# A change to a kernel

A Trainium2 kernel in Tile. Each change is traced through the code before it is run; then its result is given, and at the end why.

## The inputs

The reference program's inputs, by name, type and shape:

~~~text
x: float32 [16, 128, 128]
ctx_1024: float32 [16, 77, 128]
fside_BxSxS2_0: float32 [16, 128, 77]
mask_BxSxS2_ik1: int32 [16, 128, 77]
mask_BxS2_bf0: bool [16, 77]
mask_BxS2_bk0: bool [16, 77]
g_xattn: float32 [4]
g_ffn: float32 [4]
L0_xattn_wq_k: float32 [128, 128]
L0_xattn_wq_b: float32 [128]
L0_xattn_wk_k: float32 [128, 128]
L0_xattn_wk_b: float32 [128]
L0_xattn_wv_k: float32 [128, 128]
L0_xattn_wv_b: float32 [128]
L0_xattn_wo_k: float32 [128, 128]
L0_xattn_wo_b: float32 [128]
L0_ffn_gate_w: float32 [8, 128]
L0_ffn_w1: float32 [8, 128, 128]
L0_ffn_w2: float32 [8, 128, 128]
L1_xattn_Wq: float32 [128, 128]
L1_xattn_bq: float32 [128]
L1_xattn_Wk: float32 [128, 128]
L1_xattn_bk: float32 [128]
L1_xattn_Wv: float32 [128, 128]
L1_xattn_bv: float32 [128]
L1_xattn_Wo: float32 [128, 128]
L1_xattn_bo: float32 [128]
L1_ffn_router_w: float32 [8, 128]
L1_ffn_router_b: float32 [8]
L1_ffn_w1: float32 [8, 128, 512]
L1_ffn_b1: float32 [8, 512]
L1_ffn_w2: float32 [8, 512, 128]
L1_ffn_b2: float32 [8, 128]
L1_ffn_gamma: float32 [128]
L1_ffn_beta: float32 [128]
L2_xattn_Wq: float32 [128, 1024]
L2_xattn_bq: float32 [1024]
L2_xattn_Wk: float32 [128, 1024]
L2_xattn_bk: float32 [1024]
L2_xattn_Wv: float32 [128, 1024]
L2_xattn_bv: float32 [1024]
L2_xattn_Wo: float32 [1024, 128]
L2_xattn_bo: float32 [128]
L2_ffn_w1: float32 [512, 128]
L2_ffn_b1: float32 [512]
L2_ffn_w2: float32 [128, 512]
L2_ffn_b2: float32 [128]
L3_xattn_ln_g: float32 [128]
L3_xattn_ln_b: float32 [128]
L3_xattn_Wq: float32 [128, 512]
L3_xattn_Wkv: float32 [128, 1024]
L3_xattn_Wo: float32 [512, 128]
L3_ffn_Wr: float32 [128, 8]
L3_ffn_W1: float32 [8, 128, 512]
L3_ffn_b1: float32 [8, 512]
L3_ffn_W2: float32 [8, 512, 128]
L3_ffn_b2: float32 [8, 128]
~~~

## The kernel

This version passes the check below. Parts that the changes do not touch are left out, as marked.

~~~python
import math
from contextlib import ExitStack
import numpy as np
import concourse.bass as bass
import concourse.tile as tile
from concourse import mybir
from concourse.masks import make_identity
from concourse._compat import with_exitstack
F32 = mybir.dt.float32
F16 = mybir.dt.float16
BF16 = mybir.dt.bfloat16
F8 = mybir.dt.float8e4
# ... lines 13 to 16 left out
AX = mybir.AxisListType
PSUM = bass.MemoryType.PSUM
P = 128
B = 16
D = 128
SK = 77
NG = 4
GB = B // NG
GT = GB * P
GK = GB * SK
E = 8
# ... lines 28 to 40 left out
def kernel_body(ctx: ExitStack, tc: tile.TileContext, io):
    nc = tc.nc
    keep = ctx.enter_context(tc.tile_pool(name="keep", bufs=1))
    lnp = ctx.enter_context(tc.tile_pool(name="lnp", bufs=1))
    sm = ctx.enter_context(tc.tile_pool(name="sm", bufs=4))
    ps = ctx.enter_context(tc.tile_pool(name="ps", bufs=2, space=PSUM))
    def load(name, shape, src, dtype=F32, pool=keep, eng=None, **kw):
        t = pool.tile(shape, dtype, name=name, **kw)
        (eng or nc.sync).dma_start(out=t, in_=src)
        return t
    x = []
    for g in range(NG):
        x.append(load(f"x{g}", [P, GB, D], io["x"][g * GB:(g + 1) * GB].rearrange("b s d -> s b d")))
    cols = load("cols", [P, NCOL], io["cols"], eng=nc.scalar)
    w01 = load("w01", [P, 8, D], io["w01"], eng=nc.scalar)
    ctxT = load("ctxT", [P, B * SK], io["ctxT"], eng=nc.scalar)
    rows = load("rows", [P, NROW], io["rows"].partition_broadcast(P), eng=nc.scalar)
    ident = keep.tile([P, P], F32, name="ident")
    make_identity(nc, ident)
# ... lines 60 to 78 left out
    qb = keep.tile([P, 10], F32, name="qb")
    S8, S64 = 1.0 / math.sqrt(8.0), 0.125
    nc.vector.tensor_scalar(qb[:, 0:1], cols[:, C_BQ0:C_BQ0 + 1], S8, None, op0=ALU.mult)
    nc.vector.tensor_scalar(qb[:, 1:2], cols[:, C_BQ1:C_BQ1 + 1], S8, None, op0=ALU.mult)
    nc.vector.tensor_scalar(qb[:, 2:10], cols[:, C_BQ2:C_BQ2 + 8], S64, None, op0=ALU.mult)
    def gated_row(name, at, gate):
        t = keep.tile([P, D], F32, name=name)
        nc.vector.tensor_scalar(t, rows[:, at:at + D], tg[:, gate:gate + 1], None, op0=ALU.mult)
# ... lines 87 to 90 left out
    def rstd_of(var):
        v = sm.tile([P, GB], F32, name="ln_v")
        nc.vector.tensor_scalar(v, var, EPS, None, op0=ALU.add)
        lg = sm.tile([P, GB], F32, name="ln_lg")
        nc.scalar.activation(lg, v, AF.Ln)
        r0 = sm.tile([P, GB], F32, name="ln_r0")
        nc.scalar.activation(r0, lg, AF.Exp, scale=-0.5)
        t = sm.tile([P, GB], F32, name="ln_t")
        nc.vector.tensor_tensor(t, v, r0, ALU.mult)
        nc.vector.tensor_tensor(t, t, r0, ALU.mult)
        nc.vector.tensor_scalar(t, t, -0.5, 1.5, op0=ALU.mult, op1=ALU.add)
        r = sm.tile([P, GB], F32, name="ln_r")
        nc.vector.tensor_tensor(r, r0, t, ALU.mult)
        return r
    def norm_steps(out, src):
        mem = {}
        def stats():
            mem["mv"] = sm.tile([P, GB, 2], F32, name="ln_mv")
            st = sm.tile([P, GB, 6], F32, name="ln_st")
            for i in range(GB):
                nc.vector.bn_stats(st[:, i, :], src()[:, i, :])
                nc.vector.bn_aggr(mem["mv"][:, i, :], st[:, i, :])
        def rstd():
            mem["r"] = rstd_of(mem["mv"][:, :, 1])
        def scaled():
            o = out()
            for i in range(GB):
                nc.vector.tensor_scalar(o[:, i, :], src()[:, i, :], mem["mv"][:, i, 0:1], mem["r"][:, i:i + 1],
                                        op0=ALU.subtract, op1=ALU.mult)
        return [stats, rstd, scaled]
    def transposed(src, affine=False):
        tp = ps.tile([P, GB, P], F32, tag="M", name="tp")
        for i in range(GB):
            nc.tensor.transpose(tp[:, i, :], src[:, i, :], ident)
        out = lnp.tile([P, GT], F32, tag="xT", name="xT", bufs=4)
        flat = tp.rearrange("p a b -> p (a b)")
        if affine:
            nc.vector.tensor_scalar(out, flat, cols[:, C_LNG:C_LNG + 1], cols[:, C_LNB:C_LNB + 1],
                                    op0=ALU.mult, op1=ALU.add)
        else:
            nc.scalar.copy(out, flat)
        return out
    def layer_norm_steps(mem, g, twice=False):
        def fresh():
            mem["xn"] = lnp.tile([P, GB, D], F32, tag="xn", name="xn", bufs=3)
            return mem["xn"]
        steps = norm_steps(fresh, lambda: x[g])
        if twice:
            first = {}
            def keep_first():
                first["xn"] = mem["xn"]
            more = norm_steps(fresh, lambda: first["xn"])
            steps = steps + [lambda: (keep_first(), more[0]())] + more[1:]
        return steps
    def layer_norm(g):
        mem = {}
# ... lines 147 to 158 stand in the diff
        def run(self):
# ... lines 160 to 207 stand in the diff
            piece = (rest.reshape(1).view(np.uint32) & np.uint32(0xFFFF0000)).view(np.float32)[0]
            pieces.append(float(piece))
            rest = np.float32(rest - piece)
        digit = wk.tile([P, 1], F32, name=f"{name}d", bufs=1)
        nc.gpsimd.memset(digit, 0.0)
        for r in range(0, P, apart):
            nc.gpsimd.memset(digit[r:r + 3], pieces[0])
            for n in (1, 2):
                nc.gpsimd.affine_select(out=digit[r:r + 3], in_=digit[r:r + 3], pattern=[[0, 1]],
                                        compare_op=ALU.is_gt, fill=pieces[n], base=n, channel_multiplier=-1)
        t = wk.tile([P, B, SK], BF16, name=name, bufs=1)
        nc.gpsimd.tensor_scalar(t.rearrange("p b k -> p (b k)"), mask, sub, digit, op0=ALU.subtract, op1=ALU.mult)
        return t
    def add_key_penalty(S, j, rows_of, pen, b):
        nc.tensor.matmul(S[:, j, 0:4 * SK], lhsT=ones16[rows_of],
                         rhs=pen[rows_of, b, :].unsqueeze(1).to_broadcast([rows_of.stop - rows_of.start, 4, SK]),
                         start=True, stop=False)
    def gate_bias(layer, g):
        nc.gpsimd.tensor_tensor(x[g], x[g], gbo[layer].unsqueeze(1).to_broadcast([P, GB, D]), ALU.add)
# ... lines 227 to 233 stand in the diff
        keys = ctxT[:, g * GK:(g + 1) * GK]
        mem = {}
        def queries():
            xT = transposed(mem["xn"])
            gate_bias(layer, g)
            q_ps = ps.tile([P, GT], F32, tag="M", name="q_ps")
            nc.tensor.matmul(q_ps, lhsT=w01[:, w, :], rhs=xT, start=True, stop=True)
            mem["q"] = wk.tile([P, GT], F32, tag="qs", name="qs")
            nc.scalar.activation(mem["q"], q_ps, AF.Identity, bias=qb[:, layer:layer + 1], scale=S8)
        def keys_of():
            k_ps = ps.tile([P, GK], F32, tag="M", name="k_ps")
            nc.tensor.matmul(k_ps, lhsT=w01[:, w + 1, :], rhs=keys, start=True, stop=True)
            kT = wk.tile([P, GK], F32, tag="ks", name="ks")
            nc.scalar.activation(kT, k_ps, AF.Identity, bias=cols[:, bk:bk + 1])
            mem["k"] = wk.tile([P, 4, GK], F32, tag="k", name="kx")
            nc.gpsimd.tensor_tensor(mem["k"], kT.unsqueeze(1).to_broadcast([P, 4, GK]),
                                    headmask.unsqueeze(2).to_broadcast([P, 4, GK]), ALU.mult)
        def values(i):
            v_ps = ps.tile([P, D], F32, tag="M", name="v_ps")
            nc.tensor.matmul(v_ps[:SK], lhsT=keys[:, i * SK:(i + 1) * SK], rhs=w01[:, w + 2, :], start=True, stop=True)
# ... lines 254 to 281 stand in the diff
            mem["rT", i] = wk.tile([16, P], F32, tag="rT", name="rT")
            nc.scalar.copy(mem["rT", i], r_ps[:16])
        def sums_spread(i):
            r_ps = ps.tile([P, P], F32, tag="M", name="r_ps")
# ... lines 286 to 326 stand in the diff
        c0 = 4 * half
        keys = ctxT[:, g * GK:(g + 1) * GK]
        own = {}
        def queries(c):
            if c == 0:
                own["q"] = wk.tile([P, 4, GT], F32, tag="q", name="q")
            q_ps = ps.tile([P, GT], F32, tag="M", name="q_ps")
            nc.tensor.matmul(q_ps, lhsT=wq[:, (c0 + c) * P:(c0 + c + 1) * P], rhs=mem["xT"], start=True, stop=True)
            if has_bias:
                nc.scalar.activation(own["q"][:, c, :], q_ps, AF.Identity, bias=qb[:, 2 + c0 + c:3 + c0 + c], scale=S64)
            else:
                nc.scalar.activation(own["q"][:, c, :], q_ps, AF.Copy, scale=S64)
        def keys_of(c):
            if c == 0:
                own["k"] = wk.tile([P, 4, GK], F32, tag="k", name="k")
            k_ps = ps.tile([P, GK], F32, tag="M", name="k_ps")
            nc.tensor.matmul(k_ps, lhsT=wkv[:, (c0 + c) * P:(c0 + c + 1) * P], rhs=keys, start=True, stop=True)
            if has_bias:
                nc.vector.tensor_scalar(own["k"][:, c, :], k_ps, cols[:, C_BK2 + c0 + c:C_BK2 + c0 + c + 1], None, op0=ALU.add)
            else:
                nc.vector.tensor_copy(own["k"][:, c, :], k_ps)
        def values(i):
            v_ps = ps.tile([P, 512], F32, tag="M", name="v_ps")
            at = width + half * 512
            nc.tensor.matmul(v_ps[:SK], lhsT=keys[:, i * SK:(i + 1) * SK], rhs=wkv[:, at:at + 512], start=True, stop=True)
            own["v", i] = wk.tile([P, 512], F32, tag="v", name="v", bufs=4)
            if has_bias:
                nc.vector.tensor_tensor(own["v", i][:SK], v_ps[:SK], rows[:SK, R_BV2 + half * 512:R_BV2 + half * 512 + 512],
# ... lines 355 to 361 stand in the diff
                    add_key_penalty(S, a, at, penalty, g * GB + i)
            for c in range(4):
                for a, at in enumerate(halves):
# ... lines 365 to 377 stand in the diff
            y = ps.tile([P, D], F32, tag="M", name="y")
            for c in range(4):
# ... lines 380 to 392 stand in the diff
        ex = pool.tile([P, B, E], F32, name="r_ex")
        nc.vector.tensor_tensor(ex, lg, mx.unsqueeze(2).to_broadcast([P, B, E]), ALU.subtract)
        nc.scalar.activation(ex, ex, AF.Exp)
        sums = pool.tile([P, B], F32, name="r_sums")
        nc.vector.tensor_reduce(sums, ex, axis=AX.X, op=ALU.add)
        rs = pool.tile([P, B], F32, name="r_rs")
        nc.vector.reciprocal(rs, sums)
        pr = pool.tile([P, B, E], F32, name="r_pr")
        nc.vector.tensor_tensor(pr, ex, rs.unsqueeze(2).to_broadcast([P, B, E]), ALU.mult)
        return pr
    early = ExitStack()
    f0w = early.enter_context(tc.tile_pool(name="f0w", bufs=1))
    with tc.tile_pool(name="a0", bufs=2) as wk, tc.manual_schedule():
        m0 = load("m0", [P, B, SK], io["mask0"].rearrange("b q k -> q b k"), dtype=I32, pool=wk, bufs=1)
        gp = load("gp", [P, B, SK], io["fside"].rearrange("b q k -> q b k"), pool=wk, bufs=1)
        gw0 = load("gw0", [P, E], io["gw0"], pool=f0w)
        w1 = load("w1_0", [P, E, P], io["w1_0"], pool=f0w)
        w2 = load("w2_0", [P, E, P], io["w2_0"], pool=f0w)
        m1 = load("m1", [P, B * SK], io["mask1"].bitcast(U8).partition_broadcast(P), dtype=U8)
        m3 = load("m3", [P, B * SK], io["mask3"].bitcast(U8).partition_broadcast(P), dtype=U8)
        vxs = []
        for n in range(GB):
            vxs.append(wk.tile([P, 4, 160], F32, name=f"vx{n}", bufs=1))
# ... lines 416 to 425 stand in the diff
            t = f0.tile(shape, dtype, name=name)
            nc.gpsimd.memset(t, 1.0)
            for pattern, op, base, cm in selects:
                nc.gpsimd.affine_select(out=t, in_=t, pattern=pattern, compare_op=op, fill=0.0, base=base,
                                        channel_multiplier=cm)
            return t
        earlier = ones_and("earlier", [P, E, E], F32, ([[1, E], [-1, E]], ALU.is_gt, 0, 0))
        above = ones_and("above", [P, P], BF16, ([[1, P]], ALU.is_gt, 0, -1))
# ... lines 434 to 438 left out
        lane = f0.tile([P, 1], I32, name="lane")
        nc.gpsimd.iota(lane, pattern=[[0, 1]], base=0, channel_multiplier=1)
        lane16 = f0.tile([P, 1], I32, name="lane16")
        nc.vector.tensor_scalar(lane16, lane, 15, None, op0=ALU.bitwise_and)
# ... lines 443 to 445 left out
        lg = ps.tile([P, B, E], F32, tag="M", name="lg")
        for g in range(NG):
            _, xT = layer_norm(g)
            xTs.append(xT)
            for i in range(GB):
                nc.tensor.matmul(lg[:, g * GB + i, :], lhsT=xT[:, i * P:(i + 1) * P], rhs=gw0, start=True, stop=True)
        pr = softmax8(lg, f0)
        wide = [P, B, E, E]
        p_other = pr.unsqueeze(2).to_broadcast(wide)
        p_own = pr.unsqueeze(3).to_broadcast(wide)
        before = f0.tile(wide, F32, name="before")
        tie = f0.tile(wide, F32, name="tie")
        nc.vector.tensor_tensor(tie, p_other, p_own, ALU.is_equal)
        nc.vector.tensor_tensor(tie, tie, earlier.unsqueeze(1).to_broadcast(wide), ALU.mult)
# ... lines 460 to 462 left out
        nc.vector.tensor_reduce(rank, before, axis=AX.X, op=ALU.add)
        nc.vector.tensor_tensor(before, before, p_other, ALU.mult)
        mass = f0.tile([P, B, E], F32, name="mass")
        nc.vector.tensor_reduce(mass, before, axis=AX.X, op=ALU.add)
# ... lines 467 to 469 left out
        R = f0.tile([P, B, E], F32, name="R")
        nc.vector.tensor_tensor(R, pr, rank, ALU.subtract)
        nc.vector.tensor_tensor(R, R, chosen, ALU.mult)
        nc.vector.tensor_scalar(chosen, chosen, 1.0, 1e9, op0=ALU.subtract, op1=ALU.mult)
        nc.vector.tensor_tensor(R, R, chosen, ALU.add)
        RB = f0.tile([P, B, P], F32, name="RB")
        for g in range(NG):
            rx = f0.tile([P, GB, E, 16], F32, name="rx", bufs=2)
            nc.vector.tensor_copy(rx, R[:, g * GB:(g + 1) * GB, :].unsqueeze(3).to_broadcast([P, GB, E, 16]))
            T = ps.tile([P, GB, P], F32, tag="T", name="T")
            for i in range(GB):
                nc.tensor.transpose(T[:, i, :], rx[:, i].rearrange("p e j -> p (e j)"), ident)
            nc.vector.tensor_copy(RB[:, g * GB:(g + 1) * GB, :], T)
        low = f0.tile([P, 1], F32, name="low0")
        nc.vector.memset(low, -16.0)
        for level in range(RLEV):
            step = 16.0 ** -level
            cut = sm.tile([P, 1], F32, name="cut")
            nc.vector.scalar_tensor_tensor(cut, offs, step, low, op0=ALU.mult, op1=ALU.add)
            hit = f0.tile([P, B * P], F32, name="hit")
            cnt = sm.tile([P, 1], F32, name="cnt")
            nc.vector.tensor_scalar(hit, RB.rearrange("p b t -> p (b t)"), cut, 0.0, op0=ALU.is_ge, op1=ALU.add,
                                    accum_out=cnt)
            full = sm.tile([P, 1], F32, name="full")
            nc.vector.tensor_scalar(full, cnt, float(CAP), None, op0=ALU.is_ge)
            k_ps = ps.tile([P, 1], F32, tag="M", name="k_ps")
            nc.tensor.matmul(k_ps, lhsT=block.rearrange("p e j -> p (e j)"), rhs=full, start=True, stop=True)
            new = f0.tile([P, 1], F32, name=f"low{level + 1}")
            nc.vector.scalar_tensor_tensor(new, k_ps, step, low, op0=ALU.mult, op1=ALU.add)
            low = new
        cutd = f0.tile([P, E], F32, name="cutd")
        nc.vector.tensor_scalar(cutd, first, low, None, op0=ALU.mult)
        c_ps = ps.tile([P, E], F32, tag="M", name="c_ps")
# ... lines 503 to 506 left out
        at = f0.tile([P, B, E], BF16, name="at")
        cb = cuts.unsqueeze(1).to_broadcast([P, B, E])
        nc.vector.tensor_tensor(over, R, cb, ALU.is_gt)
        nc.vector.tensor_tensor(at, R, cb, ALU.is_equal)
        o_ps = ps.tile([P, B, E], F32, tag="M", name="o_ps")
# ... lines 512 to 514 left out
        nc.vector.tensor_reduce(room, o_ps.rearrange("p b e -> p e b"), axis=AX.X, op=ALU.add)
        nc.vector.tensor_scalar(room, room, -1.0, float(CAP), op0=ALU.mult, op1=ALU.add)
        n_ps = ps.tile([P, B * E], F32, tag="M", name="n_ps")
# ... lines 518 to 522 left out
        nc.vector.tensor_tensor(fits, n_ps.rearrange("p (b e) -> p b e", e=E),
                                room.unsqueeze(1).to_broadcast([P, B, E]), ALU.is_lt)
        nc.vector.tensor_tensor(fits, fits, at, ALU.mult)
        nc.vector.tensor_tensor(fits, fits, over, ALU.add)
        sc = f0.tile([P, B, E], F32, name="sc")
        nc.vector.tensor_tensor(sc, fits, pr, ALU.mult)
        nc.vector.tensor_scalar(sc, sc, tg[:, 4:5], None, op0=ALU.mult)
        hT = {}
        for g in range(NG):
            for e in range(E):
                h_ps = ps.tile([P, GT], F32, tag=("M", "T")[e % 2], name="h_ps")
                nc.tensor.matmul(h_ps, lhsT=w1[:, e, :], rhs=xTs[g], start=True, stop=True)
                hT[g, e] = f0.tile([P, GT], F32, name=f"h0_{g}_{e}")
                nc.scalar.activation(hT[g, e], h_ps, AF.Gelu)
        for g in range(NG):
            for i in range(GB):
                t = g * GB + i
                for e0 in range(0, E, 4):
                    y = ps.tile([P, 4, D], F32, tag=("M", "T")[e0 // 4], name="y")
# ... lines 542 to 544 left out
                    for e in range(4):
                        nc.vector.scalar_tensor_tensor(x[g][:, i, :], y[:, e, :], sc[:, t, e0 + e:e0 + e + 1],
                                                       x[g][:, i, :], op0=ALU.mult, op1=ALU.add)
    early.close()
    late = ctx.enter_context(tc.tile_pool(name="late", bufs=1))
    w1f1 = load("w1f1", [P, 4 * P], io["w1f1"], pool=late)
    w2f1 = load("w2f1", [P, 4, D], io["w2f1"].rearrange("(c p) d -> p c d", p=P), pool=late)
    wq2 = load("wq2", [P, 1024], io["wq2"], pool=late)
    wkv2 = load("wkv2", [P, 2048], io["wkv2"], pool=late)
    wo2 = load("wo2", [P, 8, D], io["wo2"].rearrange("(c p) d -> p c d", p=P), pool=late)
    w1f2 = load("w1f2", [P, 4 * P], io["w1f2"], pool=late)
    w2f2 = load("w2f2", [P, 4, D], io["w2f2"].rearrange("(c p) d -> p c d", p=P), pool=late)
    wq3 = load("wq3", [P, 512], io["wq3"], pool=late)
    wkv3 = load("wkv3", [P, 1024], io["wkv3"], pool=late)
    wo3 = load("wo3", [P, 4, D], io["wo3"].rearrange("(c p) d -> p c d", p=P), pool=late)
    wr3 = load("wr3", [P, E], io["wr3"], pool=late)
    b2f3 = load("b2f3", [E, D], io["b2f3"], pool=late)
    w3 = ctx.enter_context(tc.tile_pool(name="w3", bufs=2))
    def expert(e):
        a = load("w1f3", [P, 4 * P], io["w1f3"][e], pool=w3)
        b = load("w2f3", [P, 4, D], io["w2f3"][e].rearrange("(c p) d -> p c d", p=P), pool=w3)
        return a, b
    def first_expert_group(plan, tick, g, wk):
        mem = {}
        def shifted():
            mem["xT"] = transposed(mem["xn"])
            nc.gpsimd.tensor_tensor(mem["xn"], mem["xn"],
                                    rows[:, R_B2F1:R_B2F1 + D].unsqueeze(1).to_broadcast([P, GB, D]), ALU.add)
            mem["h"] = wk.tile([P, 4, GT], F32, tag="h", name="h", bufs=1)
        def hidden(c):
            h_ps = ps.tile([P, GT], F32, tag="M", name="h_ps")
            nc.tensor.matmul(h_ps, lhsT=w1f1[:, c * P:(c + 1) * P], rhs=mem["xT"], start=True, stop=True)
            b1 = cols[:, C_B1F1 + c:C_B1F1 + c + 1]
            if c % 2:
                nc.vector.tensor_scalar(mem["h"][:, c, :], h_ps, b1, 0.0, op0=ALU.add, op1=ALU.max)
            else:
                nc.scalar.activation(mem["h"][:, c, :], h_ps, AF.Relu, bias=b1)
        def out():
            y = ps.tile([P, GB, D], F32, tag="M", name="y")
            for i in range(GB):
                for c in range(4):
                    nc.tensor.matmul(y[:, i, :], lhsT=mem["h"][:, c, i * P:(i + 1) * P], rhs=w2f1[:, c, :],
                                     start=(c == 0), stop=(c == 3))
            mem["z"] = wk.tile([P, GB, D], F32, tag="z", name="z", bufs=1)
            nc.vector.tensor_tensor(mem["z"], y, mem["xn"], ALU.add)
        def added():
            zn = mem["z"]
# ... lines 592 to 604 stand in the diff
            mem["xT"] = transposed(mem["xn"])
            mem["h"] = wk.tile([P, 4, GT], F8, tag="hq", name="hq", bufs=1)
        def hidden(c):
            h_ps = ps.tile([P, GT], F32, tag="M", name="h_ps")
            nc.tensor.matmul(h_ps, lhsT=w1f2[:, c * P:(c + 1) * P], rhs=mem["xT"], start=True, stop=True)
            nc.vector.tensor_scalar(mem["h"][:, c, :], h_ps, cols[:, C_B1F2 + c:C_B1F2 + c + 1], 0.0,
                                    op0=ALU.add, op1=ALU.max, saturate=False)
        def out():
            y = ps.tile([P, GB, D], F32, tag="M", name="y")
            for i in range(GB):
                for c in range(4):
                    nc.tensor.matmul(y[:, i, :], lhsT=mem["h"][:, c, i * P:(i + 1) * P], rhs=w2q[:, c, :],
                                     start=(c == 0), stop=(c == 3))
# ... lines 618 to 628 stand in the diff
        def turned():
            mem["xT"] = transposed(mem["xn"], affine=twice)
# ... lines 631 to 642 stand in the diff
            vxs.append(wk.tile([P, 4, 160], F32, name=f"vx{n}", bufs=1))
            nc.gpsimd.memset(vxs[n], 0.0)
        w2q = wk.tile([P, 4, D], F8, name="w2q", bufs=1)
        nc.vector.tensor_copy(w2q, w2f2, saturate=False)
# ... lines 647 to 660 stand in the diff
        lg = ps.tile([P, B, E], F32, tag="M", name="lg")
        for g in range(NG):
            _, xT = layer_norm(g)
            xTs.append(xT)
            for i in range(GB):
                nc.tensor.matmul(lg[:, g * GB + i, :], lhsT=xT[:, i * P:(i + 1) * P], rhs=wr3, start=True, stop=True)
        pr = softmax8(lg, f3)
        pm = f3.tile([P, B], F32, name="pm")
        nc.vector.tensor_reduce(pm, pr, axis=AX.X, op=ALU.max)
# ... lines 670 to 673 left out
        efb = ef.unsqueeze(1).to_broadcast([P, B, E])
        pmb = pm.unsqueeze(2).to_broadcast([P, B, E])
        ix = f3.tile([P, B, E], F32, name="ix")
        nc.vector.tensor_tensor(ix, pr, pmb, ALU.is_lt)
        nc.vector.tensor_scalar(ix, ix, float(E), None, op0=ALU.mult)
        nc.vector.tensor_tensor(ix, ix, efb, ALU.add)
        least = f3.tile([P, B], F32, name="least")
        nc.vector.tensor_reduce(least, ix, axis=AX.X, op=ALU.min)
        wt = f3.tile([P, B, E], F32, name="wt")
        nc.vector.tensor_tensor(wt, efb, least.unsqueeze(2).to_broadcast([P, B, E]), ALU.is_equal)
        nc.vector.tensor_tensor(wt, wt, pmb, ALU.mult)
        nc.vector.tensor_scalar(wt, wt, tg[:, 7:8], None, op0=ALU.mult)
        for g in range(NG):
            T = ps.tile([P, GB, P], F32, tag="T", name="T")
            for i in range(GB):
                nc.tensor.transpose(T[:E, i, :], wt[:, g * GB + i, :], ident)
            wT = wk.tile([P, GB, P], F32, name="wT")
            nc.scalar.copy(wT[:E], T[:E])
            y = ps.tile([P, 2, GB, D], F32, tag="S", name="y")[:, 0]
# ... lines 693 to 695 left out
        for e in range(E):
            we1, we2 = ahead.pop(0)
            if e + 2 < E:
                ahead.append(expert(e + 2))
            for g in range(NG):
                hT3 = wk.tile([P, 4, GT], F32, name="hT3")
                for c in range(4):
                    h_ps = ps.tile([P, GT], F32, tag=("M", "T")[c % 2], name="h_ps")
                    nc.tensor.matmul(h_ps, lhsT=we1[:, c * P:(c + 1) * P], rhs=xTs[g], start=True, stop=True)
                    nc.scalar.activation(hT3[:, c, :], h_ps, AF.Gelu,
                                         bias=cols[:, C_B1F3 + 4 * e + c:C_B1F3 + 4 * e + c + 1])
                y = ps.tile([P, 2, GB, D], F32, tag="S", name="y")[:, 0]
# ... lines 708 to 711 left out
                for i in range(GB):
                    t = g * GB + i
                    nc.vector.scalar_tensor_tensor(x[g][:, i, :], y[:, i, :], wt[:, t, e:e + 1], x[g][:, i, :],
                                                   op0=ALU.mult, op1=ALU.add)
                if e == E - 1:
                    nc.sync.dma_start(out=io["out"][g * GB:(g + 1) * GB].rearrange("b s d -> s b d"), in_=x[g])
def _laid_out(a):
# ... lines 719 to 721 left out
    def split(v):
        return v.reshape(-1, P).T
    cols = np.concatenate(
# ... lines 725 to 727 left out
        + [split(a["L3_ffn_b1"])], axis=1)
# ... lines 729 to 731 left out
    w01 = np.stack([a[n] for n in ("L0_xattn_wq_k", "L0_xattn_wk_k", "L0_xattn_wv_k", "L0_xattn_wo_k",
                                   "L1_xattn_Wq", "L1_xattn_Wk", "L1_xattn_Wv", "L1_xattn_Wo")], axis=1)
    return {
        "x": c(a["x"]),
        "ctxT": c(a["ctx_1024"].transpose(2, 0, 1).reshape(D, B * SK)),
# ... lines 737 to 741 left out
        "gw0": c(a["L0_ffn_gate_w"].T),
        "w1_0": c(a["L0_ffn_w1"].transpose(2, 0, 1)), "w2_0": c(a["L0_ffn_w2"].transpose(2, 0, 1)),
        "w1f1": c(a["L1_ffn_w1"][0]), "w2f1": c(a["L1_ffn_w2"][0]),
        "wq2": c(a["L2_xattn_Wq"]),
        "wkv2": c(np.concatenate([a["L2_xattn_Wk"], a["L2_xattn_Wv"]], axis=1)), "wo2": c(a["L2_xattn_Wo"]),
        "w1f2": c(a["L2_ffn_w1"].T), "w2f2": c(a["L2_ffn_w2"].T),
        "wq3": c(a["L3_xattn_Wq"]), "wkv3": c(a["L3_xattn_Wkv"]), "wo3": c(a["L3_xattn_Wo"]),
        "wr3": c(a["L3_ffn_Wr"]), "b2f3": c(a["L3_ffn_b2"]),
        "w1f3": c(a["L3_ffn_W1"]), "w2f3": c(a["L3_ffn_W2"]),
    }
def kernel(**inputs):
# ... lines 753 to 757 left out
    io = {n: nc.dram_tensor(f"in_{n}", a.shape, mybir.dt.from_np(a.dtype), kind="ExternalInput").ap()
          for n, a in arrays.items()}
    io["out"] = nc.dram_tensor("out_x", (B, P, D), F32, kind="ExternalOutput").ap()
    with tile.TileContext(nc) as tc:
        kernel_body(tc, io)
    r = run_bass_kernel_spmd(nc, [{f"in_{n}": a for n, a in arrays.items()}], core_ids=[0])
    return r.results[0]["out_x"]
~~~

## The check

Each version is built for the chip and then run in the instruction-level simulator with its race detector on. The run must end, and the outputs must be finite and agree with the reference within bounds. A version can fail by a data race, a semaphore race, a deadlock, NaN or inf, wrong values, a read of memory that it has not written, or a refusal by the build. The simulator fills memory that was never written with NaN and refuses most reads of bytes that still belong to an earlier tile. Tile gives a tile its slot at its first write; tiles of one tag take their slots in the order in which the code first writes them, while other ready work may be reordered; a deadlock over slots is found when the kernel is built.

## Change 1, to the kernel above

~~~diff
--- before.py
+++ after.py
@@ -147,12 +147,12 @@
         for step in layer_norm_steps(mem, g):
             step()
         return mem["xn"], transposed(mem["xn"])
-    SC, QP, OUT, KV, YP, MID, TR = range(7)
+    SLOTS = ("Sb", "qb", "Ts", "Eb", "Ob", "kb", "Ss", "vb", "Os", "ms", "yb", "Es", "mid", "Tb")
     class Plan:
         def __init__(self):
             self.steps = {}
         def add(self, tick, slot, fn, *args):
-            self.steps.setdefault((tick, slot), []).append((fn, args))
+            self.steps.setdefault((tick, SLOTS.index(slot)), []).append((fn, args))
         def spread(self, tick, slot, fns, each=1):
             for n, fn in enumerate(fns):
                 self.add(tick + n // each, slot, fn)
@@ -160,48 +160,24 @@
             for at in sorted(self.steps):
                 for fn, args in self.steps[at]:
                     fn(*args)
-    def unit(plan, tick, wk, scores, source, weights, out):
-        mem = {}
-        def soft():
-            S = ps.tile([P, 2, 512], F32, tag="S", name="S")
-            scores(S)
-            src, head = source(S)
-            nmx = sm.tile([P, 2, 4], F32, name="nmx")
-            nc.vector.tensor_reduce(nmx, src, axis=AX.X, op=ALU.max, negate=True)
-            mem["pr"] = wk.tile([P, 8, SK], F32, tag="pr", name="pr")
-            mem["s"] = sm.tile([P, 8], F32, name="s")
-            for h in range(8):
-                nc.scalar.activation(mem["pr"][:, h, :], head(h), AF.Exp, bias=nmx[:, h // 4, h % 4:h % 4 + 1],
-                                     accum_out=mem["s"][:, h:h + 1])
-        def weigh():
-            mem["pw"] = weights(mem["pr"], mem["s"])
-        def turn():
-            mem["pT"] = []
-            for j in range(2):
-                T = ps.tile([P, 4, P], F32, tag="T", name="T")
-                for h in range(4):
-                    nc.tensor.transpose(T[:SK, h, :], mem["pw"][:, j * 4 + h, :], ident)
-                pT = wk.tile([P, 4, P], F32, tag="pT", name="pT", bufs=5)
-                if j == 0:
-                    nc.scalar.copy(pT[:SK], T[:SK])
-                else:
-                    nc.vector.tensor_copy(pT[:SK], T[:SK])
-                mem["pT"].append(pT)
-        plan.add(tick, SC, soft)
-        plan.add(tick, MID, weigh)
-        plan.add(tick + 1, TR, turn)
-        plan.add(tick + 2, OUT, lambda: out(mem["pT"]))
-    def in_bank(S):
+    def less_max(wk, lane, S, bufs):
         S4 = S[:, :, 0:4 * SK].rearrange("p a (c k) -> p a c k", k=SK)
-        return S4, lambda h: S4[:, h // 4, h % 4, :]
-    def normalized_weights(wk):
-        def weights(pr, s):
-            rinv = sm.tile([P, 8], F32, name="rinv")
-            nc.vector.reciprocal(rinv, s)
-            pw = wk.tile([P, 8, SK], F32, tag="pw", name="pw")
-            nc.gpsimd.tensor_tensor(pw, pr, rinv.unsqueeze(2).to_broadcast([P, 8, SK]), ALU.mult)
-            return pw
-        return weights
+        mx = sm.tile([P, 2, 4], F32, name="mx")
+        nc.vector.tensor_reduce(mx, S4, axis=AX.X, op=ALU.max)
+        pr = wk.tile([P, 8, SK], F32, tag=f"pr{lane}", name="pr", bufs=bufs)
+        nc.vector.tensor_tensor(pr.rearrange("p (a c) k -> p a c k", a=2), S4,
+                                mx.unsqueeze(3).to_broadcast([P, 2, 4, SK]), ALU.subtract)
+        return pr
+    def turned_weights(wk, lane, pw):
+        pTs = []
+        for j in range(2):
+            T = ps.tile([P, 4, P], F32, tag="T", name="T")
+            for h in range(4):
+                nc.tensor.transpose(T[:SK, h, :], pw[:, j * 4 + h, :], ident)
+            pT = wk.tile([P, 4, P], F32, tag=f"pT{lane}", name="pT", bufs=4)
+            nc.scalar.copy(pT[:SK], T[:SK])
+            pTs.append(pT)
+        return pTs
     def key_penalty(wk, name, mask, sub, value, apart):
         pieces, rest = [], np.float32(value)
         for _ in range(3):
@@ -227,7 +203,7 @@
     def gate(layer, g, i, y):
         nc.vector.scalar_tensor_tensor(x[g][:, i, :], y, tg[:, layer:layer + 1], x[g][:, i, :],
                                        op0=ALU.mult, op1=ALU.add)
-    def small_group(plan, tick, layer, g, wk, vxs, penalty, lead, group_prob=None):
+    def small_group(plan, tick, layer, g, wk, vxs, lead, pen, strips_pen=None, group_prob=None):
         w = 4 * layer
         bk = (C_BK0, C_BK1)[layer]
         bv = (R_BV0, R_BV1)[layer]
@@ -254,28 +230,35 @@
             bias = rows[:SK, bv:bv + D].rearrange("p (r h d) -> p r h d", h=4, d=8)
             nc.vector.tensor_tensor(vxs[i][:SK].rearrange("p r (h c) -> p r h c", c=40)[:, :, :, 0:8],
                                     v_ps[:SK].rearrange("p (r h d) -> p r h d", h=4, d=8), bias, ALU.add)
-        def scores(i, half, S):
+        def scores(i, half):
+            b = g * GB + i
+            S = ps.tile([P, 2, 512], F32, tag="S", name="S")
             strips = [slice(32 * (2 * half + j), 32 * (2 * half + j) + 32) for j in range(2)]
-            if group_prob is None:
-                for j, r in enumerate(strips):
-                    add_key_penalty(S, j, r, penalty, g * GB + i)
+            for j, r in enumerate(strips):
+                if strips_pen is not None:
+                    add_key_penalty(S, j, r, strips_pen, b)
+                else:
+                    nc.tensor.matmul(S[:, j, 0:4 * SK], lhsT=ident, rhs=pen[:, b, :].unsqueeze(1).to_broadcast([P, 4, SK]),
+                                     start=True, stop=False)
             for j, r in enumerate(strips):
                 nc.tensor.matmul(S[:, j, 0:4 * SK], lhsT=mem["q"][r, i * P:(i + 1) * P],
-                                 rhs=mem["k"][r, :, i * SK:(i + 1) * SK], start=group_prob is not None, stop=True)
-        def masked(i, S):
-            S4, _ = in_bank(S)
-            L = wk.tile([P, 8, SK], F32, tag="L", name="L")
-            L4 = L.rearrange("p (a c) k -> p a c k", a=2)
-            pen = penalty[:, g * GB + i, :].unsqueeze(1).unsqueeze(1).to_broadcast([P, 2, 4, SK])
-            nc.vector.tensor_tensor(L4, S4, pen, ALU.add)
-            return L4, lambda h: L[:, h, :]
-        def weighted(i, half, pr, s):
+                                 rhs=mem["k"][r, :, i * SK:(i + 1) * SK], start=False, stop=True)
+            mem["pr", i, half] = less_max(wk, "s", S, 4)
+        def exps(i, half):
+            pr = mem["pr", i, half]
+            nc.scalar.activation(pr, pr, AF.Exp)
+            mem["ex", i, half] = pr
+            if group_prob is not None:
+                pw = wk.tile([P, 8, SK], F32, tag="pws", name="pw", bufs=3)
+                nc.gpsimd.tensor_tensor(pw, pr, group_prob[:, g * GB + i, :].unsqueeze(1).to_broadcast([P, 8, SK]), ALU.mult)
+                mem["pr", i, half] = pw
+        def sums(i, half):
             if half == 0:
+                mem["s", i] = sm.tile([P, 16], F32, name="ss")
+            nc.vector.tensor_reduce(mem["s", i][:, 8 * half:8 * half + 8], mem["ex", i, half], axis=AX.X, op=ALU.add)
+            if half == 1:
                 mem["rinv", i] = sm.tile([P, 16], F32, name="rinvs")
-            nc.vector.reciprocal(mem["rinv", i][:, 8 * half:8 * half + 8], s)
-            pw = wk.tile([P, 8, SK], F32, tag="pw", name="pw")
-            nc.gpsimd.tensor_tensor(pw, pr, group_prob[:, g * GB + i, :].unsqueeze(1).to_broadcast([P, 8, SK]), ALU.mult)
-            return pw
+                nc.vector.reciprocal(mem["rinv", i], mem["s", i])
         def sums_turned(i):
             r_ps = ps.tile([P, P], F32, tag="M", name="r_ps")
             nc.tensor.transpose(r_ps[:16], mem["rinv", i], ident)
@@ -286,41 +269,35 @@
             nc.tensor.matmul(r_ps, lhsT=byhead, rhs=mem["rT", i], start=True, stop=True)
             mem["R", i] = wk.tile([P, P], F32, tag="R", name="R")
             nc.scalar.copy(mem["R", i], r_ps)
-        def out(i, half, pT):
-            if half == 0:
-                mem["aT", i] = wk.tile([P, P], F32, tag="aTs", name="aTs", bufs=3)
+        def turn(i, half):
+            mem["pT", i, half] = turned_weights(wk, "s", mem["pr", i, half])
+        def out(i):
+            mem["aT", i] = wk.tile([P, P], F32, tag="aTs", name="aTs")
             O = ps.tile([P, P], F32, tag="M", name="O")
             for h in range(4):
-                for j in range(2):
-                    r = 2 * half + j
+                for r in range(4):
                     nc.tensor.matmul(O[32 * r:32 * r + 32, :], lhsT=vxs[i][:SK, r, 32 * h:32 * h + 32],
-                                     rhs=pT[j][:SK, h, :], start=(h == 0), stop=(h == 3))
-            own = slice(64 * half, 64 * half + 64)
-            nc.scalar.copy(mem["aT", i][own], O[own])
-            if half == 1 and group_prob is not None:
-                nc.gpsimd.tensor_tensor(mem["aT", i], mem["aT", i], mem["R", i], ALU.mult)
+                                     rhs=mem["pT", i, r // 2][r % 2][:SK, h, :], start=(h == 0), stop=(h == 3))
+            nc.vector.tensor_tensor(mem["aT", i], O, mem["R", i], ALU.mult)
         def project(i):
             y = ps.tile([P, D], F32, tag="M", name="y")
             nc.tensor.matmul(y, lhsT=mem["aT", i], rhs=w01[:, w + 3, :], start=True, stop=True)
             gate(layer, g, i, y)
-        plan.spread(tick - lead, MID, layer_norm_steps(mem, g))
-        plan.add(tick - lead + 3, QP, queries)
-        plan.add(tick - lead + 2, KV, keys_of)
+        plan.spread(tick - lead, "mid", layer_norm_steps(mem, g))
+        plan.add(tick - lead + 3, "qb", queries)
+        plan.add(tick - lead + 2, "kb", keys_of)
         for i in range(GB):
+            t = tick + 2 * i
             for half in range(2):
-                t = tick + 2 * i + half
-                if group_prob is None:
-                    unit(plan, t, wk, lambda S, i=i, half=half: scores(i, half, S), in_bank,
-                         normalized_weights(wk), lambda pT, i=i, half=half: out(i, half, pT))
-                else:
-                    unit(plan, t, wk, lambda S, i=i, half=half: scores(i, half, S), lambda S, i=i: masked(i, S),
-                         lambda pr, s, i=i, half=half: weighted(i, half, pr, s),
-                         lambda pT, i=i, half=half: out(i, half, pT))
-            plan.add(tick + 2 * i, KV, values, i)
-            if group_prob is not None:
-                plan.add(tick + 2 * i + 2, KV, sums_turned, i)
-                plan.add(tick + 2 * i + 3, QP, sums_spread, i)
-            plan.add(tick + 2 * i + 4, YP, project, i)
+                plan.add(t + half, "Ss", scores, i, half)
+                plan.add(t + half, "Es", exps, i, half)
+                plan.add(t + half + 1, "kb", sums, i, half)
+                plan.add(t + half + 2, "Ts", turn, i, half)
+            plan.add(t + 2, "ms", values, i)
+            plan.add(t + 2, "ms", sums_turned, i)
+            plan.add(t + 3, "ms", sums_spread, i)
+            plan.add(t + 4, "Os", out, i)
+            plan.add(t + 5, "ms", project, i)
     def big_pass(plan, tick, layer, g, half, mem, wk, wq, wkv, wo, penalty):
         has_bias = layer == 2
         width = 1024 if layer == 2 else 512
@@ -355,7 +332,8 @@
                                         ALU.add)
             else:
                 nc.vector.tensor_copy(own["v", i][:SK], v_ps[:SK])
-        def scores(i, S):
+        def scores(i):
+            S = ps.tile([P, 2, 512], F32, tag="S", name="S")
             halves = [slice(0, 64), slice(64, 128)]
             if penalty is not None:
                 for a, at in enumerate(halves):
@@ -365,13 +343,25 @@
                     nc.tensor.matmul(S[:, a, c * SK:(c + 1) * SK], lhsT=own["q"][at, c, i * P:(i + 1) * P],
                                      rhs=own["k"][at, c, i * SK:(i + 1) * SK], start=penalty is None,
                                      stop=penalty is None or c == 3)
-        def out(i, pT):
+            own["pr", i] = less_max(wk, "b", S, 2)
+        def exps(i):
+            nc.scalar.activation(own["pr", i], own["pr", i], AF.Exp)
+        def weigh(i):
+            s = sm.tile([P, 8], F32, name="sb")
+            nc.vector.tensor_reduce(s, own["pr", i], axis=AX.X, op=ALU.add)
+            rinv = sm.tile([P, 8], F32, name="rinv")
+            nc.vector.reciprocal(rinv, s)
+            own["pw", i] = wk.tile([P, 8, SK], F32, tag="pwb", name="pw")
+            nc.gpsimd.tensor_tensor(own["pw", i], own["pr", i], rinv.unsqueeze(2).to_broadcast([P, 8, SK]), ALU.mult)
+        def turn(i):
+            own["pT", i] = turned_weights(wk, "b", own["pw", i])
+        def out(i):
             O = ps.tile([P, 4, P], F32, tag="M", name="O")
             for c in range(4):
                 for a in range(2):
                     h = 2 * c + a
                     nc.tensor.matmul(O[64 * a:64 * a + 64, c, :], lhsT=own["v", i][:SK, h * 64:(h + 1) * 64],
-                                     rhs=pT[a][:SK, c, :], start=True, stop=True)
+                                     rhs=own["pT", i][a][:SK, c, :], start=True, stop=True)
             own["aT", i] = wk.tile([P, 4, P], F32, tag="aT", name="aT")
             nc.scalar.copy(own["aT", i], O)
         def project(i):
@@ -380,13 +370,16 @@
                 nc.tensor.matmul(y, lhsT=own["aT", i][:, c, :], rhs=wo[:, c0 + c, :], start=(c == 0), stop=(c == 3))
             gate(layer, g, i, y)
         for c in range(4):
-            plan.add(tick - 4 + c, QP, queries, c)
-            plan.add(tick - 4 + c, KV, keys_of, c)
+            plan.add(tick - 4 + c, "qb", queries, c)
+            plan.add(tick - 4 + c, "kb", keys_of, c)
         for i in range(GB):
-            unit(plan, tick + i, wk, lambda S, i=i: scores(i, S), in_bank, normalized_weights(wk),
-                 lambda pT, i=i: out(i, pT))
-            plan.add(tick + i, KV, values, i)
-            plan.add(tick + i + 3, YP, project, i)
+            plan.add(tick + i, "Sb", scores, i)
+            plan.add(tick + i, "Eb", exps, i)
+            plan.add(tick + i, "mid", weigh, i)
+            plan.add(tick + i + 1, "Tb", turn, i)
+            plan.add(tick + i, "vb", values, i)
+            plan.add(tick + i + 2, "Ob", out, i)
+            plan.add(tick + i + 3, "yb", project, i)
     def softmax8(lg, pool):
         mx = pool.tile([P, B], F32, name="r_mx")
         nc.vector.tensor_reduce(mx, lg, axis=AX.X, op=ALU.max)
@@ -416,10 +409,11 @@
             nc.gpsimd.memset(vxs[n], 0.0)
         pen0 = wk.tile([P, B, SK], F32, name="pen0", bufs=1)
         nc.gpsimd.tensor_scalar(pen0, m0, 1.0, 1e9, op0=ALU.subtract, op1=ALU.mult)
+        tc.no_sync_barrier()
         nc.scalar.preload_act_table_set(LN_EXP)
         plan = Plan()
         for g in range(NG):
-            small_group(plan, 8 + 8 * g, 0, g, wk, vxs, pen0, 7, group_prob=gp)
+            small_group(plan, 8 + 8 * g, 0, g, wk, vxs, 7, pen0, group_prob=gp)
         plan.run()
     with tc.tile_pool(name="f0", bufs=1) as f0:
         def ones_and(name, shape, dtype, *selects):
@@ -592,13 +586,13 @@
             nc.gpsimd.tensor_tensor(zn, zn, ggamma.unsqueeze(1).to_broadcast([P, GB, D]), ALU.mult)
             nc.gpsimd.tensor_tensor(x[g], x[g], gbeta.unsqueeze(1).to_broadcast([P, GB, D]), ALU.add)
             nc.gpsimd.tensor_tensor(x[g], x[g], zn, ALU.add)
-        plan.spread(tick - 3, MID, layer_norm_steps(mem, g))
-        plan.add(tick, QP, shifted)
+        plan.spread(tick - 3, "mid", layer_norm_steps(mem, g))
+        plan.add(tick, "qb", shifted)
         for c in range(4):
-            plan.add(tick + 1, (QP, QP, KV, KV)[c], hidden, c)
-        plan.add(tick + 2, YP, out)
-        plan.spread(tick + 2, MID, norm_steps(lambda: mem["z"], lambda: mem["z"]))
-        plan.add(tick + 4, MID, added)
+            plan.add(tick + 1, ("qb", "kb", "vb", "vb")[c], hidden, c)
+        plan.add(tick + 2, "yb", out)
+        plan.spread(tick + 2, "mid", norm_steps(lambda: mem["z"], lambda: mem["z"]))
+        plan.add(tick + 4, "mid", added)
     def quantized_group(plan, tick, g, wk):
         mem = {}
         def turned():
@@ -618,11 +612,11 @@
             yq = wk.tile([P, GB, D], F16, tag="yq", name="yq", bufs=1)
             nc.vector.tensor_tensor(yq, y, b2q.unsqueeze(1).to_broadcast([P, GB, D]), ALU.add)
             nc.vector.scalar_tensor_tensor(x[g], yq, tg[:, 6:7], x[g], op0=ALU.mult, op1=ALU.add)
-        plan.spread(tick - 2, MID, layer_norm_steps(mem, g), each=2)
-        plan.add(tick, QP, turned)
+        plan.spread(tick - 2, "mid", layer_norm_steps(mem, g), each=2)
+        plan.add(tick, "qb", turned)
         for c in range(4):
-            plan.add(tick, KV, hidden, c)
-        plan.add(tick + 1, YP, out)
+            plan.add(tick, ("Ob", "kb", "vb", "ms")[c], hidden, c)
+        plan.add(tick + 1, "yb", out)
     def big_group(plan, tick, layer, g, wk, wq, wkv, wo, penalty):
         mem = {}
         twice = layer == 3
@@ -631,12 +625,14 @@
             if layer == 2:
                 gate_bias(layer, g)
         steps = layer_norm_steps(mem, g, twice)
-        plan.spread(tick - 8, MID, steps, each=2 if twice else 1)
-        plan.add(tick - 5, QP, turned)
+        plan.spread(tick - 8, "mid", steps, each=2 if twice else 1)
+        plan.add(tick - 5, "qb", turned)
         for half in range(2 if layer == 2 else 1):
             big_pass(plan, tick + 4 * half, layer, g, half, mem, wk, wq, wkv, wo, penalty)
     with tc.tile_pool(name="mid", bufs=2) as wk, tc.manual_schedule():
-        pen1 = key_penalty(wk, "pen1", m1, 0.0, -1e30, 32)
+        pen1 = wk.tile([P, B, SK], F32, name="pen1", bufs=1)
+        nc.gpsimd.tensor_scalar(pen1.rearrange("p b k -> p (b k)"), m1, -1e30, None, op0=ALU.mult)
+        pen1s = key_penalty(wk, "pen1s", m1, 0.0, -1e30, 32)
         pen3 = key_penalty(wk, "pen3", m3, 1.0, FMAX, 64)
         vxs = []
         for n in range(GB):
@@ -647,14 +643,15 @@
         b2q = wk.tile([P, D], F16, name="b2q", bufs=1)
         nc.vector.tensor_copy(b2q, rows[:, R_B2F2:R_B2F2 + D])
         ahead = [expert(e) for e in range(2)]
+        tc.no_sync_barrier()
         nc.scalar.preload_act_table_set(LN_EXP)
         plan = Plan()
         for g in range(NG):
-            small_group(plan, 8 + 8 * g, 1, g, wk, vxs, pen1, 7)
-            first_expert_group(plan, 24 + 8 * g, g, wk)
-            big_group(plan, 40 + 8 * g, 2, g, wk, wq2, wkv2, wo2, None)
-            quantized_group(plan, 52 + 8 * g, g, wk)
-            big_group(plan, (72, 76, 80, 85)[g], 3, g, wk, wq3, wkv3, wo3, pen3)
+            small_group(plan, 8 + 8 * g, 1, g, wk, vxs, 7, pen1, strips_pen=pen1s if g == 3 else None)
+            first_expert_group(plan, 22 + 8 * g, g, wk)
+            big_group(plan, 34 + 8 * g, 2, g, wk, wq2, wkv2, wo2, None)
+            quantized_group(plan, 46 + 8 * g, g, wk)
+            big_group(plan, (66, 70, 74, 79)[g], 3, g, wk, wq3, wkv3, wo3, pen3)
         plan.run()
     with tc.tile_pool(name="f3", bufs=2) as wk, tc.tile_pool(name="f3r", bufs=1) as f3:
         xTs = []
~~~

### Trace

1. Hunks in order.
 - `SLOTS` replaces seven integers. Within a tick the order is now Sb, qb, Ts, Eb, Ob, kb, Ss, vb, Os, ms, yb, Es, mid, Tb.
 - `unit`, `in_bank` and `normalized_weights` go. `less_max` (tag `pr{lane}`) and `turned_weights` (tag `pT{lane}`, bufs 4, PSUM tag T) come in.
 - `small_group`: penalty by an `ident` matmul into S; sums, reciprocals and R for both layers; one `out` per i; new ticks.
 - `big_pass`: split into scores, exps, weigh, turn, out and project; tags `prb`, `pwb`, `pTb`.
 - Layer 0 calls: `pen0` is passed as `pen`, and `tc.no_sync_barrier()` is added.
 - Expert and quantized groups: only the slots change, with the `hidden` chunks spread over more of them.
 - Mid pool: `pen1` becomes F32, `pen1s` is new. Start ticks move from 24/40/52/72.. to 22/34/46/66..

2. Are the new operands legal? The penalty matmul has `lhsT=ident` F32 and `rhs=pen[:, b, :]` broadcast F32, N = 4*77 = 308, within one bank. Output q,k is pen[q,b,k], finite times 0 or 1. In `less_max`, only S4 comes from PSUM and `mx` is in SBUF, so the one-PSUM-input rule holds. `aT = O * R` also has one PSUM input. `pen1` on gpsimd reads SBUF only. All legal.

3. Do the penalty and score matmuls collide in a bank? S bank j gets a full 128-row matmul, then a 32-row strip whose rows lie inside the first one's rows. The two strips that can overlap go to j=0 and j=1, which are different banks. Closed by `S[:, j, 0:4 * SK]`.

4. Accumulation groups in `out`: four r write quadrants 32r of one bank with `start=(h == 0)`. The Trainium skill says `first_mm` clears bits per bank and written quadrant, so the interleaved groups are independent. The head order also agrees: pr index j*4+h plus 8*half gives column 4r+h of `rinv`.

5. Data order across layers. Small g: the last project is at 8+8g+6+5 = 19+8g, slot ms; expert statistics at 22+8g-3 = 19+8g, slot mid, which is later. Expert `added` is at 26+8g mid, and big statistics at 34+8g-8 = 26+8g mid, appended after it. Big's last project is at 34+8g+4+3+3 = 44+8g yb; quantized statistics at 44+8g mid. Quantized out at g=3 is at 71 yb; layer 3 statistics at 79-8 = 71 mid. Every one lands in order.

6. Do the new score buffers suffice? `prs` has 4: pr(u) is written in Ss of tick u and turned in Ts of u+2, so at most three are live. `pws` has 3: written in Es at u, read in Ts at u+2. `prb` has 2: read in mid of the same tick. `pTb` has 4: written in Tb, read in Ob of the next tick. These hold.

7. `pTs` has 4. out(i) is at t+4 in Os and reads four tiles. turn(i+1,0) is at (t+2)+2 = t+4 in Ts, before Os, and writes two more. So ScalarE's `nc.scalar.copy(pT[:SK], T[:SK])` needs a slot that only the later out(i) frees. Does that close a cycle in layer 0? TensorE has its transposes in two T banks, then scores (freed by VectorE), then O in an M slot whose earlier holders were drained before. keys_of is at 3+8g, an odd tick, while out is at even ticks. So in layer 0 TensorE can reach out(i) without ScalarE, provided the engines advance separately. If the order is taken as one single sequence, this already stops the build.

8. Tag "k" in the mid pool: `mem["k"] = wk.tile([P, 4, GK], F32, tag="k", name="kx")` and `own["k"] = wk.tile([P, 4, GK], F32, tag="k", name="k")` share the pool's `bufs=2`. Lifetimes with the new ticks:
 - kx of g=2: keys_of at 24-7+2 = 19, last scores at 24+6+1 = 31 in Ss.
 - kx of g=3: keys_of at 27, last scores at 39.
 - big g=0 half 0: first write at 34-4 = 30 in kb, last scores at 37 in Sb.
 - big g=0 half 1: first write at 38-4 = 34 in kb.
 Before the change, big keys began at 36 and half 1 at 40 (after tick 39), so two slots sufficed.

9. Tick 30: both slots belong to kx2 and kx3. VectorE's `nc.vector.tensor_scalar(own["k"][:, c, :], k_ps, ...)` waits for TensorE's scores(3,1) at tick 31. Can TensorE get there? k_ps holds one M bank. Small g=2 out(1), t=26, is at 30 in Os: its O takes the second M bank, and its `tensor_tensor(mem["aT", i], O, ...)` sits behind the stalled VectorE instruction. Then values(2), t=28, is at 30 in ms and needs a third M bank; M has 2. TensorE stops before tick 31. VectorE waits for TensorE and TensorE for VectorE.

10. Tick 34 is the same question over a longer reach: half 1's k needs a slot while half 0's k lives to 37 and kx3 to 39. VectorE stalled at 34 in kb cannot run later `less_max` calls, and the S tag has two tiles, while TensorE must pass the small S tile of 34 and the S tiles of 35 and 36 (small and big each) to reach 37. This cycle stands even if tick 30 were survived by VectorE slipping.

11. Could reordering undo it? Other ready work may move, but the block is under `tc.manual_schedule()`, whose order the plan lays out; how far it binds is left open here. That leaves some doubt.

12. Space: mid grows by about 20 KiB (`pen1` 4928 B, pr/pw 9856 B, pT 6144 B, less 512 B). `NROW`, `NCOL` and the constants are left out, so the total cannot be formed; a refusal remains possible.

13. Weighing: the "k" tag has three overlapping lives for two slots from tick 30 and again from 34, with engines waiting on each other; `pTs` points the same way. Values, banks and data order look sound. The forecast is a slot deadlock, found when the mid phase is built, if not already at `pTs` in layer 0.

Verdict before the run: it deadlocks (chance of passing: 8 in 100).

### Result

The version deadlocked.

~~~text
DeadlockException: Deadlock detected!
Tile w1f3_8483 (needed by I-8484, InstDMACopy from kernel.py::49) is waiting for a slot of tag 'w1f3' (without tag= or offset=, a tile's tag is its name) of pool 'w3' (bufs=2); all of that tag's slots are held by w1f3_2657, w1f3_2661.
Tile w2f3_8485 (needed by I-8486, InstDMACopy from kernel.py::49) is waiting for a slot of tag 'w2f3' (without tag= or offset=, a tile's tag is its name) of pool 'w3' (bufs=2); all of that tag's slots are held by w2f3_2659, w2f3_2663.
Tile k_3892 (needed by I-3895, InstTensorScalarPtr from kernel.py::322) is waiting for a slot of tag 'k' (without tag= or offset=, a tile's tag is its name) of pool 'mid' (bufs=2); all of that tag's slots are held by kx_3196, kx_3691.
Tile v_ps_3927 (needed by I-3928, InstMatmult from kernel.py::229) is waiting for a slot of tag 'M' of pool 'ps' (bufs=2); all of that tag's slots are held by O_3909, k_ps_3893.
If the tiles on a line above must be live at the same time, raise bufs= for their tag or give some of them another tag.
  line 758, in kernel: with tile.TileContext(nc) as tc:
~~~

## Trying a fix

Steps 8 and 9 found it: k_3892 is the big pass's first keys, kx_3196 and kx_3691 are groups 2 and 3, k_ps_3893 and O_3909 fill M. Step 10's later overlap needs the same third slot; the w3 lines follow.

~~~diff
--- before.py
+++ after.py
@@ -175,5 +175,5 @@
             for h in range(4):
                 nc.tensor.transpose(T[:SK, h, :], pw[:, j * 4 + h, :], ident)
-            pT = wk.tile([P, 4, P], F32, tag=f"pT{lane}", name="pT", bufs=4)
+            pT = wk.tile([P, 4, P], F32, tag=f"pT{lane}", name="pT", bufs=4 if lane == "s" else 2)
             nc.scalar.copy(pT[:SK], T[:SK])
             pTs.append(pT)
@@ -222,5 +222,5 @@
             kT = wk.tile([P, GK], F32, tag="ks", name="ks")
             nc.scalar.activation(kT, k_ps, AF.Identity, bias=cols[:, bk:bk + 1])
-            mem["k"] = wk.tile([P, 4, GK], F32, tag="k", name="kx")
+            mem["k"] = wk.tile([P, 4, GK], F32, tag="k", name="kx", bufs=3)
             nc.gpsimd.tensor_tensor(mem["k"], kT.unsqueeze(1).to_broadcast([P, 4, GK]),
                                     headmask.unsqueeze(2).to_broadcast([P, 4, GK]), ALU.mult)
@@ -316,5 +316,5 @@
         def keys_of(c):
             if c == 0:
-                own["k"] = wk.tile([P, 4, GK], F32, tag="k", name="k")
+                own["k"] = wk.tile([P, 4, GK], F32, tag="k", name="k", bufs=3)
             k_ps = ps.tile([P, GK], F32, tag="M", name="k_ps")
             nc.tensor.matmul(k_ps, lhsT=wkv[:, (c0 + c) * P:(c0 + c + 1) * P], rhs=keys, start=True, stop=True)
@@ -327,5 +327,5 @@
             at = width + half * 512
             nc.tensor.matmul(v_ps[:SK], lhsT=keys[:, i * SK:(i + 1) * SK], rhs=wkv[:, at:at + 512], start=True, stop=True)
-            own["v", i] = wk.tile([P, 512], F32, tag="v", name="v", bufs=4)
+            own["v", i] = wk.tile([P, 512], F32, tag="v", name="v", bufs=3)
             if has_bias:
                 nc.vector.tensor_tensor(own["v", i][:SK], v_ps[:SK], rows[:SK, R_BV2 + half * 512:R_BV2 + half * 512 + 512],
~~~

At ticks 30, 34 and 38 three key tiles live, never four. The third slot costs 4928 bytes; two fewer pTb and one fewer v return 6144. pTb is read in Ob before Tb writes again, and v in Ob two ticks on, so neither waits on later work. Risks: the left-out constants may already overfill SBUF, and pTs still frees in Os what Ts awaits, though the second M slot should carry TensorE there. Chance of passing: 77 in 100.

The patched version passed the check.

The patched version, not run on a chip, passed: the fault is cured with the schedule kept. The pass also bears out that four `pTs` slots suffice. What it gives up is slack in "v" and `pTb`; those two hunks were not tested alone, so their need is not proven. The forecast's balance holds for the mid pool: in layer 0's pool "a0", which allocates neither tag, the 4928 bytes are not returned.

## Why change 1 failed

The rule, from the message: an instruction waits for a slot while all the slots of its tile's tag are held; the last use of at least one holder must therefore be reachable without any work that stands behind the waiting instruction. Before the change, `big_group(plan, 40 + 8 * g, 2, ...)` put the first keys of the two halves at ticks 36 and 40, after the small groups' last scores at 31 and 39, so two slots served.

On a chip. The build stops while the instructions are being ordered, so no program exists and nothing reaches a chip.

The trace in hindsight. Step 9 decided it: its account of both tags matches the message.

Step 12 is false: "mid grows by about 20 KiB". Layer 1 now also allocates tags "rT" and "R", two slots of 512 bytes each, 2048 in all, so 20416 becomes 22464 bytes, about 22 KiB. The total rested on left-out lines; the pass shows that the patched version fits.

The first result settles step 11's doubt: reordering did not undo the cycle. It also answers the last sentence of step 7: the build got past layer 0 and stopped in the mid pool. The patched version keeps four `pTs` slots and passes, so that order closes no cycle, and step 13's "`pTs` points the same way" is not borne out.

Step 10's later cycle at tick 34 was not reached by the failing build; the third slot serves it too. Step 3's "full 128-row matmul" does not hold for g=3 of layer 1, where `strips_pen=pen1s if g == 3 else None` gives 32-row penalty strips; each strip uses the same rows as its score matmul, so the step's conclusion stands.

To carry over. When a change moves a stage in a schedule, list first-write and last-use ticks for every tile sharing a pool tag. Where more tiles are live than the tag has slots, check whether anything that the slot's releasing reader needs, such as the draining of a PSUM tile, stands behind the instruction that waits for the slot.
